# A change to a kernel

A Trainium2 kernel in raw Bass. Each change is traced through the code before it is run; then its result is given, and at the end why.

## The inputs

The reference program's inputs, by name, type and shape:

~~~text
x: float32 [4, 128, 128, 128]
L0_conv_ln0_g: float32 [128]
L0_conv_ln0_b: float32 [128]
L0_conv_ln1_g: float32 [128]
L0_conv_ln1_b: float32 [128]
L0_conv_ln2_g: float32 [128]
L0_conv_ln2_b: float32 [128]
L0_conv_W_out: float32 [128, 128]
L0_conv_W_whiten: float32 [128, 128]
L0_conv_W_key: float32 [512, 128]
L0_conv_W_recep: float32 [128, 128]
L0_conv_W_value: float32 [128, 512]
L0_ffn_W: float32 [128, 128]
L0_ffn_V: float32 [128, 128]
L0_ffn_gamma: float32 [128]
L0_ffn_beta: float32 [128]
~~~

## The kernel

This version passes the check below. Parts that the changes do not touch are left out, as marked.

~~~python
import concourse.bass as bass
from concourse import mybir
from contextlib import ExitStack
def metaformer_kernel(nc, x, ln0_g, ln0_b, ln1_g, ln1_b, ln2_g, ln2_b,
                      W_out, W_whiten, W_key, W_recep, W_value,
                      W_ffn, V_ffn, bn_gamma, bn_beta, out):
    f32, f32r, i32 = mybir.dt.float32, mybir.dt.float32r, mybir.dt.int32
    ALU, ACT, AX = mybir.AluOpType, mybir.ActivationFunctionType, mybir.AxisListType
    B, C, H, Wd = x.shape
    T = H * Wd
    N = 512
    NT = B * T // N
    TPB = T // N
    HB = W_key.shape[0] // C
    L = 32
    CPT = N // L
    NC = T // L
    BLK = N // C
# ... lines 19 to 23 left out
    LN_EPS = 1e-5
    KAPPA = (1.0 + LN_EPS) ** -0.5
    EPS0 = LN_EPS * 1e-6 / (1.0 + LN_EPS)
    x_d = x.rearrange("b c h w -> b c (h w)")
    out_d = out.rearrange("b c h w -> b c (h w)")
    xp_d = nc.dram_tensor("x_prime", (C, NT * N), f32, kind="Internal").ap()
    wx_d = nc.dram_tensor("w_x", (C, NT * N), f32, kind="Internal").ap()
    ctx = ExitStack()
    with ctx:
        def sb(name, cols, dt=f32, rows=C):
            return ctx.enter_context(nc.sbuf_tensor(name, [rows, cols], dt))
        def sem(name):
            return ctx.enter_context(nc.semaphore(name))
        def sems(name, n):
            return [sem(f"{name}{i}") for i in range(n)]
        ident = sb("ident", C)
        center = sb("center", C)
        neg_half = sb("neg_half", BLK)
        vecs = sb("vecs", 8)
        g1, b1, g2, b2, gamma, beta = (vecs[:, k:k + 1] for k in range(2, 8))
        ln0_rows = sb("ln0_rows", 2 * N)
        g0_row, b0_row = ln0_rows[:, 0:N], ln0_rows[:, N:2 * N]
        hid_bias = sb("hid_bias", HB + 1)
        key_hi, key_lo = sb("key_hi", HB * C, f32r), sb("key_lo", HB * C, f32r)
        rec_hi, rec_lo = sb("rec_hi", C, f32r), sb("rec_lo", C, f32r)
        wf_T = sb("wf_T", C)
        value_T = sb("value_T", HB * C)
        small_T = sb("small_T", 4 * C)
        out_T, rec_T, ffn_T, V_T = (small_T[:, k * C:(k + 1) * C] for k in range(4))
        y2_hi, y2_lo = sb("y2_hi", N, f32r), sb("y2_lo", N, f32r)
        wx_even = sb("wx_even", T)
        arena = sb("arena", 44 * N)
        wx_buf = [wx_even[:, :], arena[:, 0:T]]
        arena_at = [0]
        def tile(n=1):
            at = arena_at[0]
# ... lines 60 to 74 stand in the diff
        LNS = ("0", "1", "2", "e")
        st = {k: sb(f"st{k}", BLK * 6) for k in LNS}
        mv = {k: sb(f"mv{k}", BLK * 2) for k in LNS}
        veps = {k: sb(f"veps{k}", BLK) for k in LNS}
        rs = {k: sb(f"rs{k}", BLK) for k in LNS}
        shift0 = sb("shift0", BLK)
        bn_parts = sb("bn_parts", NT * 6)
        bn_mv = sb("bn_mv", 2)
        bn_small = sb("bn_small", 3)
        bn_scale = sb("bn_scale", 1)
        bn_bias = sb("bn_bias", 1)
        warm_y = sb("warm_y", NC)
        start_y = sb("start_y", NC)
        pre = sb("pre", NC)
        diff = pre
        agree = sb("agree", B)
        agree_all = sb("agree_all", 1)
# ... lines 92 to 98 stand in the diff
        wx_stored = sems("wx_stored", 2)
# ... lines 100 to 113 stand in the diff
        wx_back = sems("wx_back", 2)
        stage_in = sems("stage_in", 3)
        stage_out = sems("stage_out", 3)
        z_mm, pre_ok, y_ok = sems("z_mm", G), sems("pre_ok", G), sems("y_ok", G)
        start_ok, added, checked, checked_part, flag_mm, flag_part, flag_ok = (
            sem(n) for n in ("start_ok", "added", "checked", "checked_part", "flag_mm", "flag_part", "flag_ok"))
# ... lines 120 to 135 stand in the diff
        def wait(eng, s, count):
            if not isinstance(count, int) or count > 0:
                eng.wait_ge(s, count)
        def ring(base, m, size, each=16):
            return base * (each // size) + each * (m // size + 1)
        seq_wx = wx_even[:, 0:B * N].rearrange("c (b n) -> c b n", b=B)
        seq_xp = wx_even[:, B * N:2 * B * N].rearrange("c (b n) -> c b n", b=B)
        seq_y_buf = start_y[:, 0:B]
        seq_pre_buf = pre[:, 0:B]
        def blocks(ap):
            return ap.rearrange("p (j c) -> p j c", c=C)
        def by_block(buf):
            return buf[:, :].rearrange("p (j k) -> p j k", j=BLK)
        def per_token(ap):
            return ap.unsqueeze(2).to_broadcast([C, BLK, C])
        def by_step(buf):
            return buf.rearrange("p (t s c) -> p t s c", s=L, c=CPT)
        def group_of(buf, g, s):
            return by_step(buf)[:, g * GT:(g + 1) * GT, bass.ds(s, 1), :].rearrange("p t s c -> p (t s) c")
        def cols(ap):
            return ap.rearrange("p (t c) -> p t c", c=CPT)
        block = ctx.enter_context(nc.Block())
        @block.sync
        def _(sp):
            for k, v in enumerate((ln0_g, ln0_b, ln1_g, ln1_b, ln2_g, ln2_b, bn_gamma, bn_beta)):
                sp.dma_start(vecs[:, k:k + 1], v.rearrange("(c o) -> c o", o=1)).then_inc(weights_in, 16)
            for k, v in enumerate((ln0_g, ln0_b)):
                for j in range(BLK):
                    at = k * N + j * C
                    sp.dma_start(ln0_rows[:, at:at + C], v.partition_broadcast(C)).then_inc(weights_in, 16)
            sp.dma_start(hid[0][:, :].rearrange("p (j c) -> p j c", c=C),
                         W_key.rearrange("(j p) c -> p j c", p=C)).then_inc(weights_in, 16)
            sp.dma_start(hid[1][:, :], W_value).then_inc(weights_in, 16)
            for k, w in enumerate((W_out, W_recep, W_ffn, V_ffn)):
                sp.dma_start(hid[2][:, k * C:(k + 1) * C], w).then_inc(weights_in, 16)
# ... lines 171 to 186 stand in the diff
                if b == 2:
                    for s in wx_stored:
                        sp.wait_ge(s, 16 * TPB // 2)
                    sp.dma_start(wx_buf[0], wx_d[:, 0:T]).then_inc(wx_back[0], 16)
# ... lines 191 to 197 stand in the diff
            sp.wait_ge(bn_ok, NT)
            sp.dma_start(wx_buf[1], wx_d[:, T:2 * T]).then_inc(wx_back[1], 16)
            SW = 4 * N
            NS = NT // 4
            def stage_load(k):
                if k >= 3:
                    sp.wait_ge(stage_out[k % 3], 16 * (k // 3))
                sp.dma_start(stage[:, (k % 3) * SW:(k % 3 + 1) * SW], xp_d[:, k * SW:(k + 1) * SW])\
                  .then_inc(stage_in[k % 3], 16)
            stage_load(0)
            stage_load(1)
            for k in range(NS):
                if k + 2 < NS:
                    stage_load(k + 2)
                sp.wait_ge(added, 4 * (k + 1))
                b, col = k // (TPB // 4), k % (TPB // 4) * SW
                sp.dma_start(out_d[b, :, col:col + SW], stage[:, (k % 3) * SW:(k % 3 + 1) * SW])\
                  .then_inc(stage_out[k % 3], 16)
                if (k + 1) % (TPB // 4) == 0 and b + 2 < B:
                    sp.wait_ge(checked, b + 1)
                    sp.dma_start(wx_buf[b % 2], wx_d[:, (b + 2) * T:(b + 3) * T]).then_inc(wx_back[b % 2], 16)
            for s in range(3):
                sp.wait_ge(stage_out[s], 16 * ((NS - 1 - s) // 3 + 1))
            sp.wait_ge(flag_ok, 1)
            ok = sp.alloc_register("sp_ok")
            sp.reg_load(ok, agree_i[0:1, 0:1])
            with sp.If_eq(ok, 0):
                with sp.Fori(0, TPB) as t:
                    for dst, src in ((seq_wx, wx_d), (seq_xp, xp_d)):
                        sp.dma_start(dst, src.rearrange("c (b n) -> c b n", b=B)[:, :, bass.ds(t * N, N)])\
                          .then_inc(seq_in, 16)
                    sp.wait_ge(seq_add, (t + 1) * N)
                    sp.dma_start(out_d.rearrange("b c n -> c b n")[:, :, bass.ds(t * N, N)], seq_xp)\
                      .then_inc(seq_out, 16)
                    sp.wait_ge(seq_out, (t + 1) * 16)
                    sp.sem_inc(seq_free, 1)
            with sp.Else():
                sp.nop()
        @block.tensor
        def _(pe):
            pe.wait_ge(weights_in, 16 * PREP_DMAS)
# ... lines 239 to 245 stand in the diff
            pe.matmul(p_u[:, 0:C], center[:, :], ffn_T, start=True, stop=True)
            pe.matmul(p_ha[:, :], hid[3][:, 0:C], sg, start=True, stop=True)
            pe.matmul(p_hb[:, 0:C], hid[3][:, 0:C], rec_T, start=True, stop=True).then_inc(pe_prep, 1)
            pe.wait_ge(dve_prep, 10)
            for j in range(HB):
# ... lines 251 to 257 stand in the diff
                    mm = pe.transpose(bank[:, j * C:(j + 1) * C], tile[:, j * C:(j + 1) * C], ident[:, :])
                return mm
            def mm3(bank, hi, lo, m_hi, m_lo):
# ... lines 261 to 327 stand in the diff
            pe.wait_ge(bn_ok, NT)
            for b in range(B):
                done = b * (WARM + L)
                with pe.Fori(1, WARM) as w:
                    for g in range(G):
                        pe.wait_ge(y_ok[g], w + done)
                        v_y(g, warm_y[:, g * GC:(g + 1) * GC])
                pe.wait_ge(start_ok, 2 * b + 2)
                for g in range(G):
                    v_y(g, start_y[:, g * GC:(g + 1) * GC])
                with pe.Fori(1, L) as s:
                    for g in range(G):
# ... lines 340 to 342 left out
            pe.transpose(banks[2][0:1, 0:C], agree_all[:, :], ident[:, :]).then_inc(flag_mm, 1)
# ... lines 344 to 346 left out
            with pe.If_eq(ok, 0):
                pe.wait_ge(seq_zero, 1)
                pe.matmul(banks[3][:, 0:B], V_T, seq_y_buf, start=True, stop=True).then_inc(seq_z, 1)
                with pe.Fori(1, T) as k:
                    pe.wait_ge(seq_y, k)
                    pe.matmul(banks[3][:, 0:B], V_T, seq_y_buf, start=True, stop=True).then_inc(seq_z, 1)
            with pe.Else():
                pe.nop()
        @block.vector
        def _(dve):
            dve.wait_ge(pool_prep, 3)
            dve.wait_ge(weights_in, 16 * PREP_DMAS)
            dve.tensor_scalar(center[:, :], ident[:, :], -1.0 / C, None, ALU.add).then_inc(dve_prep, 1)
# ... lines 360 to 366 stand in the diff
            dve.tensor_copy(y1, p_ha[:, :]).then_inc(dve_prep, 1)
            dve.tensor_copy(gate[:, 0:C], p_hb[:, 0:C]).then_inc(dve_prep, 1)
            dve.tensor_scalar(y2, p_ha[:, :], g2, None, ALU.mult).then_inc(dve_prep, 1)
            dve.tensor_scalar(u[:, 0:C], p_hb[:, 0:C], g2, None, ALU.mult).then_inc(dve_prep, 1)
# ... lines 371 to 461 stand in the diff
            dve.wait_ge(bn_dve, 1)
            dve.tensor_scalar(bn_small[:, 0:1], bn_mv[:, 1:2], LN_EPS, None, ALU.add).then_inc(bn_dve, 1)
            dve.wait_ge(bn_pool, 1)
            dve.tensor_tensor(bn_scale[:, :], gamma, bn_small[:, 1:2], ALU.mult).then_inc(bn_dve, 1)
            dve.wait_ge(bn_dve, 3)
            dve.tensor_tensor(bn_small[:, 2:3], bn_mv[:, 0:1], bn_scale[:, :], ALU.mult).then_inc(bn_dve, 1)
            dve.wait_ge(bn_dve, 4)
            dve.tensor_tensor(bn_bias[:, :], beta, bn_small[:, 2:3], ALU.subtract).then_inc(bn_ready, 1)
            for b in range(B):
                buf = wx_buf[b % 2]
                done = b * (WARM - 1 + L)
                y_done = b * (WARM + L)
                def argument(g, s, count):
                    dve.wait_ge(z_mm[g], count)
                    dve.scalar_tensor_tensor(out=cols(pre[:, g * GC:(g + 1) * GC]), in0=group_of(buf, g, s),
                                             scalar=bn_scale[:, 0:1], in1=cols(banks[g][:, 0:GC]),
                                             op0=ALU.mult, op1=ALU.add).then_inc(pre_ok[g], 1)
                dve.wait_ge(bn_ready, 1)
                dve.wait_ge(wx_back[b % 2], 16 * (b // 2 + 1))
                with dve.Fori(1, WARM) as w:
                    for g in range(G):
                        argument(g, w + (L - WARM), w + done)
# ... lines 484 to 489 left out
                with dve.Fori(1, L) as s:
                    for g in range(G):
                        argument(g, s, s + done + WARM)
                for g in range(G):
                    dve.wait_ge(y_ok[g], y_done + WARM + L)
                dve.tensor_tensor(cols(diff[:, :]), by_step(buf)[:, :, L - 1, :], cols(warm_y[:, :]), ALU.subtract)\
                   .then_inc(checked_part, 1)
                dve.wait_ge(checked_part, 4 * b + 1)
                dve.tensor_tensor(diff[:, :], diff[:, :], diff[:, :], ALU.mult).then_inc(checked_part, 1)
# ... lines 499 to 506 left out
            dve.tensor_reduce(agree_f[:, :], banks[2][0:1, 0:C], AX.X, ALU.min).then_inc(flag_part, 1)
# ... lines 508 to 512 left out
            with dve.If_eq(ok, 0):
                dve.memset(seq_y_buf, 0.0).then_inc(seq_zero, 1)
                with dve.Fori(0, TPB) as t:
                    with dve.Fori(0, CPT) as c:
                        with dve.Fori(0, L) as s:
                            k = t * N + c * L + s
                            dve.wait_ge(seq_in, (t + 1) * 32)
                            dve.wait_ge(seq_z, k + 1)
                            dve.scalar_tensor_tensor(out=seq_pre_buf, in0=seq_wx[:, :, bass.ds(s * CPT + c, 1)]
                                                     .rearrange("p b o -> p (b o)"),
                                                     scalar=bn_scale[:, 0:1], in1=banks[3][:, 0:B],
                                                     op0=ALU.mult, op1=ALU.add).then_inc(seq_pre, 1)
                            dve.wait_ge(seq_y, k + 1)
                            at = seq_xp[:, :, bass.ds(c * L + s, 1)].rearrange("p b o -> p (b o)")
                            dve.tensor_tensor(at, at, seq_y_buf, ALU.add).then_inc(seq_add, 1)
            with dve.Else():
                dve.nop()
        @block.scalar
# ... lines 531 to 550 stand in the diff
                    for j in range(BLK):
# ... lines 552 to 585 stand in the diff
                buf = wx_buf[b % 2]
                done = b * (WARM - 1 + L)
                def state(g, dst, count):
                    act.wait_ge(pre_ok[g], count)
                    act.activation(dst, cols(pre[:, g * GC:(g + 1) * GC]), ACT.Sigmoid, bias=bn_bias[:, 0:1])\
                       .then_inc(y_ok[g], 1)
                act.wait_ge(wx_back[b % 2], 16 * (b // 2 + 1))
                if b:
                    act.wait_ge(checked, b)
                for g in range(G):
                    act.activation(cols(warm_y[:, g * GC:(g + 1) * GC]), group_of(buf, g, L - WARM), ACT.Sigmoid,
                                   bias=bn_bias[:, 0:1], scale=bn_scale[:, 0:1]).then_inc(y_ok[g], 1)
                with act.Fori(1, WARM) as w:
# ... lines 599 to 602 left out
                with act.Fori(1, L) as s:
# ... lines 604 to 608 left out
            with act.If_eq(ok, 0):
                with act.Fori(0, T) as k:
                    act.wait_ge(seq_pre, k + 1)
                    act.activation(seq_y_buf, seq_pre_buf, ACT.Sigmoid, bias=bn_bias[:, 0:1]).then_inc(seq_y, 1)
            with act.Else():
                act.nop()
        @block.gpsimd
        def _(pool):
            pool.memset(ident[:, :], 0.0).then_inc(pool_prep, 1)
            pool.memset(neg_half[:, :], -0.5).then_inc(pool_prep, 1)
            pool.wait_ge(pool_prep, 2)
            pool.affine_select(out=ident[:, :], in_=ident[:, :], compare_op=ALU.not_equal, fill=1.0,
                               base=0, pattern=[[-1, C]], channel_multiplier=1).then_inc(pool_prep, 1)
            pool.wait_ge(dve_prep, 15)
            def inv_root(k, readers, base, n):
                wait(pool, var_ok[k], base + n + 1)
                for s_ in readers:
# ... lines 626 to 652 stand in the diff
            for b in range(B):
                for g in range(G):
                    pool.wait_ge(y_ok[g], (b + 1) * (WARM + L))
                for t in range(TPB):
                    k = (b * TPB + t) // 4
                    if t % 4 == 0:
                        pool.wait_ge(stage_in[k % 3], 16 * (k // 3 + 1))
                    at = stage[:, ((k % 3) * 4 + t % 4) * N:((k % 3) * 4 + t % 4 + 1) * N]\
                        .rearrange("p (c s) -> p c s", s=L)
                    pool.tensor_tensor(at, at, wx_buf[b % 2][:, t * N:(t + 1) * N]
                                       .rearrange("p (s c) -> p c s", c=CPT), ALU.add).then_inc(added, 1)
_INS = ['x', 'L0_conv_ln0_g', 'L0_conv_ln0_b', 'L0_conv_ln1_g', 'L0_conv_ln1_b', 'L0_conv_ln2_g',
# ... lines 665 to 680 left out
~~~

## The check

Each version is built for the chip and then run in the instruction-level simulator with its race detector on. The run must end, and the outputs must be finite and agree with the reference within bounds. A version can fail by a data race, a semaphore race, a deadlock, NaN or inf, wrong values, a read of memory that it has not written, or a refusal by the build. The simulator fills memory that was never written with NaN and refuses most reads of bytes that still belong to an earlier tile.

## Change 1, to the kernel above

~~~diff
--- before.py
+++ after.py
@@ -60,15 +60,16 @@
             arena_at[0] += n
             return [arena[:, (at + k) * N:(at + k + 1) * N] for k in range(n)]
         x_in = tile(8)
-        (xn,), (xg,), (t0,), (u,), (t0_c,) = (tile() for _ in range(5))
+        (xn,), (xg,), (u,) = (tile() for _ in range(3))
+        t0, t1 = tile(2), tile(2)
         (sg,), (y1,), (gate,), (y2,) = (tile() for _ in range(4))
-        t1 = tile(4)
+        xt = tile(4)
         relu = tile(HB)
         hid = tile(HB)
         recep = tile(2)
-        (rkv,), (t2,) = tile(), tile()
+        (rkv,) = tile()
         xp = tile(2)
-        (un,), (un_c,) = tile(), tile()
+        (wn,) = tile()
         wx = tile(2)
         assert arena_at[0] <= 44
         stage = arena[:, T:T + 3 * 4 * N]
@@ -92,7 +93,8 @@
         agree_f = sb("agree_f", 1, rows=1)
         agree_i = sb("agree_i", 1, i32, rows=1)
         banks = [ctx.enter_context(nc.psum_tensor(f"bank{k}", [C, N], f32)) for k in range(8)]
-        p_x, p_t1, p_xp, p_u, p_ha, p_hb, p_kv, p_wx = banks
+        p_x, p_u, p_xp, p_wx, p_ha, p_hb, p_y2, p_kv = banks
+        p_hid = (p_hb, p_ha, p_y2, p_hb)
         weights_in, pool_prep, dve_prep, pe_prep = (sem(n) for n in ("weights_in", "pool_prep", "dve_prep", "pe_prep"))
         x_loaded = sems("x_loaded", 8)
         xp_stored = sems("xp_stored", 2)
@@ -100,14 +102,14 @@
         var_ok = {k: sem(f"var{k}_ok") for k in LNS}
         mv_part = {k: sem(f"mv{k}_part") for k in LNS}
         aggr_turn = sem("aggr_turn")
-        shift0_ok, u_ok, y2_ok, un_ok, gate_ok, y2_lo_ok, rkv_ok, t1_ok, xp_ok, bn_ok = (
-            sem(n) for n in ("shift0_ok", "u_ok", "y2_ok", "un_ok", "gate_ok", "y2_lo_ok", "rkv_ok", "t1_ok", "xp_ok", "bn_ok"))
+        shift0_ok, u_ok, y2_ok, wn_ok, y2_lo_ok, rkv_ok, t1_ok, xt_ok, bn_ok = (
+            sem(n) for n in ("shift0_ok", "u_ok", "y2_ok", "wn_ok", "y2_lo_ok", "rkv_ok", "t1_ok", "xt_ok", "bn_ok"))
         rs_ok = {k: sem(f"rs{k}_ok") for k in LNS}
-        xg_ok, t0_ok, t2_ok = (sem(n) for n in ("xg_ok", "t0_ok", "t2_ok"))
-        hid_ok, t0_c_ok, sg_ok, y1_ok, xn_ok, y2_hi_ok, un_c_ok, recep_ok, relu_ok, wx_ok = (
-            sem(n) for n in ("hid_ok", "t0_c_ok", "sg_ok", "y1_ok", "xn_ok", "y2_hi_ok", "un_c_ok", "recep_ok", "relu_ok", "wx_ok"))
-        x_tr, t1_tr, xp_tr, t0_tr, u_tr, y2_tr, un_tr = (
-            sem(n) for n in ("x_tr", "t1_tr", "xp_tr", "t0_tr", "u_tr", "y2_tr", "un_tr"))
+        xg_ok, t0_ok, gate_ok, xp_ok = (sem(n) for n in ("xg_ok", "t0_ok", "gate_ok", "xp_ok"))
+        hid_ok, sg_ok, y1_ok, xn_ok, y2_hi_ok, recep_ok, relu_ok, wx_ok = (
+            sem(n) for n in ("hid_ok", "sg_ok", "y1_ok", "xn_ok", "y2_hi_ok", "recep_ok", "relu_ok", "wx_ok"))
+        x_tr, t1_tr, xp_tr, u_tr, y2_tr, wn_tr = (
+            sem(n) for n in ("x_tr", "t1_tr", "xp_tr", "u_tr", "y2_tr", "wn_tr"))
         att_mm, rec_mm, hid_mm, kva_mm, kv_mm, wx_mm = (
             sem(n) for n in ("att_mm", "rec_mm", "hid_mm", "kva_mm", "kv_mm", "wx_mm"))
         bn_dve, bn_pool, bn_ready = sem("bn_dve"), sem("bn_pool"), sem("bn_ready")
@@ -120,16 +122,16 @@
         seq_in, seq_out, seq_free, seq_z, seq_pre, seq_y, seq_add, seq_zero = (
             sem(n) for n in ("seq_in", "seq_out", "seq_free", "seq_z", "seq_pre", "seq_y", "seq_add", "seq_zero"))
         PREP_DMAS = 8 + 2 * BLK + 7
-        LAG = 4
-        LOOP = (0, NT - 8)
-        PER_LOOP = range(7, 15)
+        LAG = 7
+        FIRST = LAG + 3
+        LOOP_END = (NT - FIRST) // 8 * 8
         def phase1(eng, step):
-            for i in range(PER_LOOP[0]):
+            for i in range(FIRST):
                 step(0, i)
-            with eng.Fori(LOOP[0], LOOP[1] - 7, 8) as base:
-                for m in PER_LOOP:
+            with eng.Fori(0, LOOP_END - 7, 8) as base:
+                for m in range(FIRST, FIRST + 8):
                     step(base, m)
-            for i in range(LOOP[1] + PER_LOOP[0], NT + LAG):
+            for i in range(FIRST + LOOP_END, NT + LAG):
                 step(0, i)
         def live(base, n):
             return not isinstance(base, int) or 0 <= base + n < NT
@@ -171,16 +173,17 @@
             sp.dma_start(hid[3][:, 0:C], W_whiten).then_inc(weights_in, 16)
             def load_and_store(b, base, m):
                 if live(base, m - 8):
-                    wait(sp, xp_ok, base + m - 7)
+                    wait(sp, xt_ok, base + m - 7)
                 if live(base, m):
                     col = (base + m - b * TPB) * N
                     sp.dma_start(x_in[m % 8], x_d[b, :, bass.ds(col, N)]).then_inc(x_loaded[m % 8], 16)
-                if live(base, m - 8):
-                    sp.dma_start(xp_d[:, bass.ds((base + m - 8) * N, N)], xp[m % 2]).then_inc(xp_stored[m % 2], 16)
-                if live(base, m - 9):
-                    wait(sp, wx_ok, base + m - 8)
-                    sp.dma_start(wx_d[:, bass.ds((base + m - 9) * N, N)], wx[(m - 9) % 2])\
-                      .then_inc(wx_stored[(m - 9) % 2], 16)
+                if live(base, m - 10):
+                    wait(sp, xp_ok, base + m - 9)
+                    sp.dma_start(xp_d[:, bass.ds((base + m - 10) * N, N)], xp[m % 2]).then_inc(xp_stored[m % 2], 16)
+                if live(base, m - 12):
+                    wait(sp, wx_ok, base + m - 11)
+                    sp.dma_start(wx_d[:, bass.ds((base + m - 12) * N, N)], wx[m % 2])\
+                      .then_inc(wx_stored[m % 2], 16)
             for m in range(16):
                 load_and_store(0, 0, m)
             for b in range(B):
@@ -191,7 +194,7 @@
                 with sp.Fori(max(b * TPB, 16), (b + 1) * TPB - 7, 8) as base:
                     for m in range(8):
                         load_and_store(b, base, m)
-            for m in range(NT, NT + 9):
+            for m in range(NT, NT + 12):
                 load_and_store(B - 1, 0, m)
             for s in xp_stored + wx_stored:
                 sp.wait_ge(s, 16 * NT // 2)
@@ -239,7 +242,7 @@
             pe.wait_ge(pool_prep, 3)
             for j in range(HB):
                 pe.transpose(p_x[:, j * C:(j + 1) * C], hid[0][:, j * C:(j + 1) * C], ident[:, :])
-                pe.transpose(p_t1[:, j * C:(j + 1) * C], hid[1][:, j * C:(j + 1) * C], ident[:, :])
+                pe.transpose(p_y2[:, j * C:(j + 1) * C], hid[1][:, j * C:(j + 1) * C], ident[:, :])
                 mm = pe.transpose(p_xp[:, j * C:(j + 1) * C], hid[2][:, j * C:(j + 1) * C], ident[:, :])
             mm.then_inc(pe_prep, 1)
             pe.wait_ge(dve_prep, 5)
@@ -251,7 +254,7 @@
                 pe.matmul(p_kv[:, j:j + 1], y1[:, j * C:(j + 1) * C], b2, start=True, stop=True)
             pe.matmul(p_kv[:, HB:HB + 1], gate[:, 0:C], b2, start=True, stop=True)
             pe.matmul(p_x[:, :], center[:, :], y2, start=True, stop=True)
-            pe.matmul(p_t1[:, 0:C], center[:, :], u[:, 0:C], start=True, stop=True).then_inc(pe_prep, 1)
+            pe.matmul(p_y2[:, 0:C], center[:, :], u[:, 0:C], start=True, stop=True).then_inc(pe_prep, 1)
             pe.wait_ge(dve_prep, 15)
             def turn(bank, tile):
                 for j in range(BLK):
@@ -261,67 +264,72 @@
                 pe.matmul(bank, lo, m_hi, start=True, stop=False)
                 pe.matmul(bank, hi, m_lo, start=False, stop=False)
                 return pe.matmul(bank, hi, m_hi, start=False, stop=True)
+            def mm_tokens(bank, tile, weights):
+                for j in range(BLK):
+                    mm = pe.matmul(bank[:, j * C:(j + 1) * C], tile[:, j * C:(j + 1) * C], weights,
+                                   start=True, stop=True)
+                return mm
             def step(base, m):
-                n0, n1, n2, n3, n4 = (m - k for k in range(5))
+                n0, n1, n2, n3, n4, n5, n6 = (m - k for k in range(7))
+                def hidden(j):
+                    mm3(p_hid[j][:, :], key_hi[:, j * C:(j + 1) * C], key_lo[:, j * C:(j + 1) * C],
+                        y2_hi[:, :], y2_lo[:, :]).then_inc(hid_mm, 1)
+                def value(second):
+                    for j in range(2 * second, 2 * second + 2):
+                        wait(pe, hid_ok, 4 * (base + n4) + j + 1)
+                        mm = pe.matmul(p_kv[:, :], value_T[:, j * C:(j + 1) * C], hid[j],
+                                       start=(j == 0), stop=(j == HB - 1))
+                    mm.then_inc(kv_mm if second else kva_mm, 1)
                 if live(base, n0):
                     wait(pe, x_loaded[n0 % 8], ring(base, n0, 8))
                     wait(pe, xn_ok, base + n0)
                     turn(p_x, x_in[n0 % 8]).then_inc(x_tr, 1)
+                if live(base, n3):
+                    wait(pe, y2_ok, base + n3 + 1)
+                    wait(pe, relu_ok, 4 * (base + n3) - 1)
+                    turn(p_y2, y2).then_inc(y2_tr, 1)
+                if live(base, n2):
+                    wait(pe, gate_ok, base + n2 + 1)
+                    mm_tokens(p_u, gate, out_T).then_inc(att_mm, 1)
+                if live(base, n4):
+                    wait(pe, rkv_ok, base + n4)
+                    value(0)
+                if live(base, n5):
+                    wait(pe, xp_ok, base + n5 + 1)
+                    wait(pe, wx_ok, base + n5 - 1)
+                    turn(p_xp, xp[n5 % 2]).then_inc(xp_tr, 1)
+                if live(base, n4):
+                    value(1)
+                if live(base, n3):
+                    wait(pe, y2_hi_ok, base + n3 + 1)
+                    wait(pe, y2_lo_ok, base + n3 + 1)
+                    mm3(p_ha[:, :], rec_hi[:, :], rec_lo[:, :], y2_hi[:, :], y2_lo[:, :]).then_inc(rec_mm, 1)
+                    wait(pe, relu_ok, 4 * (base + n3))
+                    hidden(0)
+                if live(base, n1):
+                    wait(pe, u_ok, base + n1 + 1)
+                    wait(pe, t1_ok, base + n1)
+                    turn(p_u, u).then_inc(u_tr, 1)
                 if live(base, n2):
                     wait(pe, t1_ok, base + n2 + 1)
-                    wait(pe, y2_lo_ok, base + n2)
-                    turn(p_t1, t1[n2 % 4]).then_inc(t1_tr, 1)
-                if live(base, n4):
-                    wait(pe, xp_ok, base + n4 + 1)
-                    wait(pe, un_c_ok, base + n4)
-                    turn(p_xp, xp[n4 % 2]).then_inc(xp_tr, 1)
-                def value(second):
-                    for j in range(2 * second, 2 * second + 2):
-                        wait(pe, hid_ok, 4 * (base + n3) + j + 1)
-                        mm = pe.matmul(p_kv[:, :], value_T[:, j * C:(j + 1) * C], hid[j],
-                                       start=(j == 0), stop=(j == HB - 1))
-                    mm.then_inc(kv_mm if second else kva_mm, 1)
-                if live(base, n3):
-                    wait(pe, rkv_ok, base + n3)
-                    value(0)
-                if live(base, n1):
-                    wait(pe, t0_ok, base + n1 + 1)
-                    wait(pe, t1_ok, base + n1)
-                    turn(p_u, t0).then_inc(t0_tr, 1)
-                    wait(pe, u_ok, base + n1 + 1)
-                    wait(pe, t0_c_ok, base + n1 + 1)
-                    turn(p_u, u).then_inc(u_tr, 1)
-                if live(base, n3):
-                    value(1)
-                if live(base, n2):
-                    wait(pe, y2_ok, base + n2 + 1)
-                    turn(p_t1, y2).then_inc(y2_tr, 1)
-                if live(base, n1):
-                    wait(pe, gate_ok, base + n1 + 1)
-                    pe.matmul(p_u[:, :], out_T, gate, start=True, stop=True).then_inc(att_mm, 1)
-                if live(base, n4):
-                    wait(pe, un_ok, base + n4 + 1)
-                    turn(p_xp, un).then_inc(un_tr, 1)
-                def hidden(blocks):
-                    for j in blocks:
-                        if j == 1:
-                            wait(pe, recep_ok, base + n2 + 1)
-                        if j >= 2:
-                            wait(pe, relu_ok, 4 * (base + n2) + j - 1)
-                        mm3((p_hb, p_ha)[j % 2][:, :], key_hi[:, j * C:(j + 1) * C], key_lo[:, j * C:(j + 1) * C],
-                            y2_hi[:, :], y2_lo[:, :]).then_inc(hid_mm, 1)
-                if live(base, n2):
-                    wait(pe, y2_hi_ok, base + n2 + 1)
-                    wait(pe, y2_lo_ok, base + n2 + 1)
-                    wait(pe, relu_ok, 4 * (base + n2))
-                    mm3(p_ha[:, :], rec_hi[:, :], rec_lo[:, :], y2_hi[:, :], y2_lo[:, :]).then_inc(rec_mm, 1)
-                    hidden((0, 1))
-                if live(base, n4):
-                    wait(pe, un_c_ok, base + n4 + 1)
-                    wait(pe, wx_ok, base + n4)
-                    pe.matmul(p_wx[:, :], wf_T[:, :], un_c, start=True, stop=True).then_inc(wx_mm, 1)
-                if live(base, n2):
-                    hidden((2, 3))
+                    wait(pe, wn_ok, base + n2 - 3)
+                    turn(p_wx, t1[n2 % 2]).then_inc(t1_tr, 1)
+                if live(base, n3):
+                    wait(pe, recep_ok, base + n3 + 1)
+                    hidden(1)
+                    hidden(2)
+                if live(base, n6):
+                    wait(pe, wn_ok, base + n6 + 1)
+                    if live(base, n5):
+                        wait(pe, mv_part["e"], 2 * (base + n5) + 1)
+                    turn(p_xp, wn).then_inc(wn_tr, 1)
+                if live(base, n3):
+                    wait(pe, relu_ok, 4 * (base + n3) + 1)
+                    hidden(3)
+                if live(base, n5):
+                    if live(base, n2):
+                        wait(pe, xt_ok, base + n2 + 1)
+                    mm_tokens(p_wx, xp[n5 % 2], wf_T[:, :]).then_inc(wx_mm, 1)
             phase1(pe, step)
             def v_y(g, y):
                 pe.matmul(banks[g][:, 0:GC], V_T, y, start=True, stop=True).then_inc(z_mm[g], 1)
@@ -360,7 +368,7 @@
             dve.tensor_scalar(g0_row, g0_row, KAPPA, None, ALU.mult).then_inc(dve_prep, 1)
             dve.wait_ge(pe_prep, 1)
             dve.tensor_copy(sg, p_x[:, :]).then_inc(dve_prep, 1)
-            dve.tensor_copy(value_T[:, :], p_t1[:, :]).then_inc(dve_prep, 1)
+            dve.tensor_scalar(value_T[:, :], p_y2[:, :], 2.0, None, ALU.mult).then_inc(dve_prep, 1)
             dve.tensor_copy(small_T[:, :], p_xp[:, :]).then_inc(dve_prep, 1)
             dve.wait_ge(pe_prep, 2)
             dve.tensor_copy(wf_T[:, :], p_u[:, 0:C]).then_inc(dve_prep, 1)
@@ -371,91 +379,102 @@
             dve.wait_ge(pe_prep, 3)
             dve.tensor_copy(hid_bias[:, :], p_kv[:, 0:HB + 1]).then_inc(dve_prep, 1)
             dve.tensor_copy(key_hi[:, :], p_x[:, :]).then_inc(dve_prep, 1)
-            dve.tensor_copy(rec_hi[:, :], p_t1[:, 0:C]).then_inc(dve_prep, 1)
+            dve.tensor_copy(rec_hi[:, :], p_y2[:, 0:C]).then_inc(dve_prep, 1)
             dve.wait_ge(dve_prep, 13)
             dve.tensor_tensor(key_lo[:, :], p_x[:, :], key_hi[:, :].bitcast(f32), ALU.subtract).then_inc(dve_prep, 1)
-            dve.tensor_tensor(rec_lo[:, :], p_t1[:, 0:C], rec_hi[:, :].bitcast(f32), ALU.subtract).then_inc(dve_prep, 1)
-            def token_stats(k, tile, eps, base, n):
+            dve.tensor_tensor(rec_lo[:, :], p_y2[:, 0:C], rec_hi[:, :].bitcast(f32), ALU.subtract).then_inc(dve_prep, 1)
+            def sums(k, tile, base, n):
                 wait(dve, mv_part[k], 2 * (base + n))
                 for j in range(BLK):
                     s_ = dve.bn_stats(st[k][:, 6 * j:6 * j + 6], tile[:, j * C:(j + 1) * C])
                 s_.then_inc(mv_part[k], 1)
+            def mean_var(k, base, n):
                 wait(dve, mv_part[k], 2 * (base + n) + 1)
+                wait(dve, var_ok[k], base + n)
                 dve.sem_inc(aggr_turn, 1)
                 for j in range(BLK):
                     s_ = dve.bn_aggr(mv[k][:, 2 * j:2 * j + 2], st[k][:, 6 * j:6 * j + 6])
                 s_.then_inc(mv_part[k], 1)
+            def add_eps(k, eps, base, n):
                 wait(dve, mv_part[k], 2 * (base + n) + 2)
                 wait(dve, rs_ok[k], base + n)
                 dve.tensor_scalar(veps[k][:, :], by_block(mv[k])[:, :, 1], eps, None, ALU.add).then_inc(var_ok[k], 1)
-            def scale_tokens(dst, k, bank):
-                return dve.tensor_tensor(blocks(dst), blocks(bank[:, :]), per_token(rs[k][:, :]), ALU.mult)
+            def scale_tokens(dst, k, src):
+                return dve.tensor_tensor(blocks(dst), blocks(src), per_token(rs[k][:, :]), ALU.mult)
             def step(base, m):
-                n0, n1, n2, n3, n4 = (m - k for k in range(5))
-                if live(base, n1):
-                    wait(dve, rs_ok["1"], base + n1 + 1)
-                    wait(dve, u_tr, base + n1)
-                    for j in range(BLK):
-                        s_ = dve.tensor_scalar(u[:, j * C:(j + 1) * C], t0[:, j * C:(j + 1) * C],
-                                               mv["1"][:, 2 * j:2 * j + 1], rs["1"][:, j:j + 1],
-                                               ALU.subtract, ALU.mult)
-                    s_.then_inc(u_ok, 1)
+                n0, n1, n2, n3, n4, n5, n6, n7 = (m - k for k in range(8))
                 if live(base, n0):
                     wait(dve, x_tr, base + n0 + 1)
+                    sums("0", p_x, base, n0)
                     wait(dve, shift0_ok, base + n0)
-                    token_stats("0", p_x, EPS0, base, n0)
-                if live(base, n2):
-                    wait(dve, t1_tr, base + n2 + 1)
-                    token_stats("2", p_t1, LN_EPS, base, n2)
+                    mean_var("0", base, n0)
+                    add_eps("0", EPS0, base, n0)
+                if live(base, n2):
+                    wait(dve, att_mm, base + n2 + 1)
+                    wait(dve, t1_tr, base + n2 - 1)
+                    wait(dve, y2_ok, base + n2 - 1)
+                    dve.tensor_tensor(t1[n2 % 2], p_u[:, :], t0[n2 % 2], ALU.add).then_inc(t1_ok, 1)
+                if live(base, n6):
+                    wait(dve, rs_ok["e"], base + n6 + 1)
+                    wait(dve, wx_mm, base + n6 + 1)
+                    wait(dve, wn_tr, base + n6)
+                    scale_tokens(wn, "e", p_wx[:, :]).then_inc(wn_ok, 1)
                 if live(base, n0):
                     wait(dve, rs_ok["0"], base + n0 + 1)
                     wait(dve, xn_ok, base + n0)
                     dve.scalar_tensor_tensor(out=shift0[:, :], in0=by_block(mv["0"])[:, :, 0], scalar=-1.0,
                                              in1=rs["0"][:, :], op0=ALU.mult, op1=ALU.mult).then_inc(shift0_ok, 1)
+                if live(base, n2):
+                    wait(dve, t1_ok, base + n2 + 1)
+                    sums("2", t1[n2 % 2], base, n2)
+                if live(base, n3):
+                    wait(dve, y2_hi_ok, base + n3 + 1)
+                    wait(dve, hid_mm, 4 * (base + n3))
+                    dve.tensor_tensor(y2_lo[:, :], p_y2[:, :], y2_hi[:, :].bitcast(f32), ALU.subtract)\
+                       .then_inc(y2_lo_ok, 1)
+                if live(base, n2):
+                    mean_var("2", base, n2)
+                if live(base, n1):
+                    wait(dve, rs_ok["1"], base + n1 + 1)
+                    wait(dve, u_tr, base + n1)
+                    for j in range(BLK):
+                        s_ = dve.tensor_scalar(u[:, j * C:(j + 1) * C], t0[n1 % 2][:, j * C:(j + 1) * C],
+                                               mv["1"][:, 2 * j:2 * j + 1], rs["1"][:, j:j + 1],
+                                               ALU.subtract, ALU.mult)
+                    s_.then_inc(u_ok, 1)
+                if live(base, n5):
+                    wait(dve, xp_tr, base + n5 + 1)
+                    sums("e", p_xp, base, n5)
                 if live(base, n4):
-                    wait(dve, xp_tr, base + n4 + 1)
-                    token_stats("e", p_xp, LN_EPS, base, n4)
+                    wait(dve, kv_mm, base + n4 + 1)
+                    wait(dve, recep_ok, base + n4 + 1)
+                    wait(dve, xp_ok, base + n4)
+                    dve.tensor_tensor(rkv, p_kv[:, :], recep[n4 % 2], ALU.mult).then_inc(rkv_ok, 1)
+                if live(base, n2):
+                    add_eps("2", LN_EPS, base, n2)
+                if live(base, n5):
+                    mean_var("e", base, n5)
+                if live(base, n2):
+                    wait(dve, t1_tr, base + n2 + 1)
+                    wait(dve, xp_ok, base + n2 - 3)
+                    dve.scalar_tensor_tensor(out=xt[n2 % 4], in0=p_wx[:, :], scalar=2.0, in1=x_in[n2 % 8],
+                                             op0=ALU.mult, op1=ALU.add).then_inc(xt_ok, 1)
+                if live(base, n0):
+                    wait(dve, t0_ok, base + n0 + 1)
+                    sums("1", t0[n0 % 2], base, n0)
+                if live(base, n7):
+                    wait(dve, wx_ok, base + n7 + 1)
+                    dve.bn_stats(bn_parts[:, bass.ds((base + n7) * 6, 6)], wx[n7 % 2]).then_inc(bn_ok, 1)
+                if live(base, n5):
+                    add_eps("e", LN_EPS, base, n5)
                 if live(base, n2):
                     wait(dve, rs_ok["2"], base + n2 + 1)
                     wait(dve, y2_tr, base + n2)
-                    scale_tokens(y2, "2", p_t1).then_inc(y2_ok, 1)
-                if live(base, n1):
-                    wait(dve, sg_ok, base + n1 + 1)
-                    wait(dve, y1_ok, base + n1 + 1)
-                    wait(dve, att_mm, base + n1)
-                    dve.tensor_tensor(gate, y1, sg, ALU.mult).then_inc(gate_ok, 1)
-                if live(base, n4):
-                    wait(dve, rs_ok["e"], base + n4 + 1)
-                    wait(dve, un_tr, base + n4)
-                    scale_tokens(un, "e", p_xp).then_inc(un_ok, 1)
-                if live(base, n2):
-                    wait(dve, y2_hi_ok, base + n2 + 1)
-                    wait(dve, hid_mm, 4 * (base + n2))
-                    dve.tensor_tensor(y2_lo[:, :], p_t1[:, :], y2_hi[:, :].bitcast(f32), ALU.subtract)\
-                       .then_inc(y2_lo_ok, 1)
-                if live(base, n3):
-                    wait(dve, kv_mm, base + n3 + 1)
-                    wait(dve, recep_ok, base + n3 + 1)
-                    wait(dve, t2_ok, base + n3)
-                    dve.tensor_tensor(rkv, p_kv[:, :], recep[n3 % 2], ALU.mult).then_inc(rkv_ok, 1)
-                if live(base, n1):
-                    wait(dve, att_mm, base + n1 + 1)
-                    wait(dve, t0_c_ok, base + n1 + 1)
-                    wait(dve, t2_ok, base + n1 - 3)
-                    dve.tensor_tensor(t1[n1 % 4], p_u[:, :], t0_c, ALU.add).then_inc(t1_ok, 1)
+                    scale_tokens(y2, "2", t1[n2 % 2]).then_inc(y2_ok, 1)
                 if live(base, n0):
-                    wait(dve, t0_ok, base + n0 + 1)
                     wait(dve, u_ok, base + n0)
-                    token_stats("1", t0, LN_EPS, base, n0)
-                if live(base, n3):
-                    wait(dve, t2_ok, base + n3 + 1)
-                    wait(dve, xp_stored[n3 % 2], ring(base, n3 - 2, 2))
-                    wait(dve, xp_tr, base + n3 - 1)
-                    dve.scalar_tensor_tensor(out=xp[n3 % 2], in0=t2, scalar=2.0, in1=x_in[n3 % 8],
-                                             op0=ALU.mult, op1=ALU.add).then_inc(xp_ok, 1)
-                if live(base, n4):
-                    wait(dve, wx_ok, base + n4 + 1)
-                    dve.bn_stats(bn_parts[:, bass.ds((base + n4) * 6, 6)], wx[n4 % 2]).then_inc(bn_ok, 1)
+                    mean_var("1", base, n0)
+                    add_eps("1", LN_EPS, base, n0)
             phase1(dve, step)
             dve.wait_ge(bn_ok, NT)
             dve.bn_aggr(bn_mv[:, :], bn_parts[:, :]).then_inc(bn_dve, 1)
@@ -531,20 +550,22 @@
         def _(act):
             act.wait_ge(dve_prep, 15)
             def step(base, m):
-                n0, n1, n2, n3, n4 = (m - k for k in range(5))
-                if live(base, n3):
-                    for j in range(HB):
+                n0, n1, _, n3, _, _, n6 = (m - k for k in range(7))
+                def relus(blocks_):
+                    for j in blocks_:
+                        wait(act, hid_mm, 4 * (base + n3) + j + 1)
+                        wait(act, hid_ok, 4 * (base + n3) - 3 + j)
+                        act.activation(relu[j], p_hid[j][:, :], ACT.Relu,
+                                       bias=hid_bias[:, j:j + 1]).then_inc(relu_ok, 1)
+                def squares(blocks_):
+                    for j in blocks_:
                         wait(act, relu_ok, 4 * (base + n3) + j + 1)
                         wait(act, kva_mm if j < 2 else kv_mm, base + n3)
                         act.activation(hid[j], relu[j], ACT.Square).then_inc(hid_ok, 1)
-                if live(base, n1):
-                    wait(act, t0_tr, base + n1 + 1)
-                    wait(act, t1_ok, base + n1)
-                    act.activation(t0_c, p_u[:, :], ACT.Copy).then_inc(t0_c_ok, 1)
-                    wait(act, u_tr, base + n1 + 1)
-                    wait(act, gate_ok, base + n1)
-                    act.activation(sg, p_u[:, :], ACT.Sigmoid, bias=b1, scale=g1).then_inc(sg_ok, 1)
-                    act.activation(y1, p_u[:, :], ACT.Identity, bias=b1, scale=g1).then_inc(y1_ok, 1)
+                if live(base, n3):
+                    wait(act, y2_tr, base + n3 + 1)
+                    wait(act, hid_mm, 4 * (base + n3))
+                    act.activation(y2_hi[:, :], p_y2[:, :], ACT.Copy).then_inc(y2_hi_ok, 1)
                 if live(base, n0):
                     wait(act, shift0_ok, base + n0 + 1)
                     wait(act, xg_ok, base + n0)
@@ -552,34 +573,29 @@
                         s_ = act.activation(xn[:, j * C:(j + 1) * C], p_x[:, j * C:(j + 1) * C], ACT.Identity,
                                             bias=shift0[:, j:j + 1], scale=rs["0"][:, j:j + 1])
                     s_.then_inc(xn_ok, 1)
-                if live(base, n2):
-                    wait(act, y2_tr, base + n2 + 1)
-                    wait(act, hid_mm, 4 * (base + n2))
-                    act.activation(y2_hi[:, :], p_t1[:, :], ACT.Copy).then_inc(y2_hi_ok, 1)
-                if live(base, n4):
-                    wait(act, un_tr, base + n4 + 1)
-                    wait(act, wx_mm, base + n4)
-                    act.activation(un_c, p_xp[:, :], ACT.Copy).then_inc(un_c_ok, 1)
-                def relus(blocks_):
-                    for j in blocks_:
-                        wait(act, hid_mm, 4 * (base + n2) + j + 1)
-                        wait(act, hid_ok, 4 * (base + n2) - 3 + j)
-                        act.activation(relu[j], (p_hb, p_ha)[j % 2][:, :], ACT.Relu, bias=hid_bias[:, j:j + 1])\
-                           .then_inc(relu_ok, 1)
-                if live(base, n2):
-                    wait(act, rec_mm, base + n2 + 1)
-                    wait(act, rkv_ok, base + n2 - 1)
-                    act.activation(recep[n2 % 2], p_ha[:, :], ACT.Sigmoid, bias=hid_bias[:, HB:HB + 1])\
+                if live(base, n3):
+                    wait(act, rec_mm, base + n3 + 1)
+                    wait(act, rkv_ok, base + n3 - 1)
+                    act.activation(recep[n3 % 2], p_ha[:, :], ACT.Sigmoid, bias=hid_bias[:, HB:HB + 1])\
                        .then_inc(recep_ok, 1)
-                    relus((0, 1))
-                if live(base, n4):
-                    wait(act, wx_mm, base + n4 + 1)
-                    wait(act, wx_stored[n4 % 2], ring(base, n4 - 2, 2))
-                    wait(act, bn_ok, base + n4 - 1)
-                    act.activation(wx[n4 % 2].rearrange("p (s c) -> p c s", c=CPT),
-                                   p_wx[:, :].rearrange("p (c s) -> p c s", s=L), ACT.Copy).then_inc(wx_ok, 1)
-                if live(base, n2):
-                    relus((2, 3))
+                    relus((0,))
+                if live(base, n1):
+                    wait(act, u_tr, base + n1 + 1)
+                    wait(act, gate_ok, base + n1)
+                    act.activation(sg, p_u[:, :], ACT.Sigmoid, bias=b1, scale=g1).then_inc(sg_ok, 1)
+                    act.activation(y1, p_u[:, :], ACT.Identity, bias=b1, scale=g1).then_inc(y1_ok, 1)
+                if live(base, n3):
+                    relus((1, 2))
+                if live(base, n6):
+                    wait(act, wn_tr, base + n6 + 1)
+                    wait(act, wx_stored[n6 % 2], ring(base, n6 - 2, 2))
+                    wait(act, bn_ok, base + n6 - 1)
+                    act.activation(wx[n6 % 2].rearrange("p (s c) -> p c s", c=CPT),
+                                   p_xp[:, :].rearrange("p (c s) -> p c s", s=L), ACT.Copy).then_inc(wx_ok, 1)
+                if live(base, n3):
+                    squares((0, 1, 2))
+                    relus((3,))
+                    squares((3,))
             phase1(act, step)
             act.wait_ge(bn_ready, 1)
             for b in range(B):
@@ -626,27 +642,34 @@
                     wait(pool, s_, base + n)
                 pool.tensor_tensor(rs[k][:, :], veps[k][:, :], neg_half[:, :], ALU.pow).then_inc(rs_ok[k], 1)
             def step(base, m):
-                n0, n1, n2, n3, n4 = (m - k for k in range(5))
+                n0, n1, n2, _, n4, n5 = (m - k for k in range(6))
                 if live(base, n0):
                     inv_root("0", (xn_ok,), base, n0)
-                if live(base, n2):
-                    inv_root("2", (y2_ok,), base, n2)
-                if live(base, n4):
-                    inv_root("e", (un_ok,), base, n4)
+                if live(base, n1):
+                    inv_root("1", (u_ok,), base, n1)
                 if live(base, n0):
                     wait(pool, xn_ok, base + n0 + 1)
                     wait(pool, t0_ok, base + n0)
                     pool.tensor_tensor(xg, xn, g0_row, ALU.mult).then_inc(xg_ok, 1)
                     wait(pool, xg_ok, base + n0 + 1)
-                    wait(pool, t0_tr, base + n0)
-                    wait(pool, u_ok, base + n0)
-                    pool.tensor_tensor(t0, xg, b0_row, ALU.add).then_inc(t0_ok, 1)
-                if live(base, n3):
-                    wait(pool, rkv_ok, base + n3 + 1)
-                    wait(pool, xp_ok, base + n3)
-                    pool.tensor_tensor(t2, rkv, t1[n3 % 4], ALU.add).then_inc(t2_ok, 1)
-                if live(base, n0):
-                    inv_root("1", (u_ok,), base, n0)
+                    wait(pool, t1_ok, base + n0 - 1)
+                    wait(pool, u_ok, base + n0 - 1)
+                    pool.tensor_tensor(t0[n0 % 2], xg, b0_row, ALU.add).then_inc(t0_ok, 1)
+                if live(base, n4):
+                    wait(pool, rkv_ok, base + n4 + 1)
+                    wait(pool, xt_ok, base + n4 + 1)
+                    wait(pool, xp_stored[n4 % 2], ring(base, n4 - 2, 2))
+                    wait(pool, wx_mm, base + n4 - 1)
+                    pool.tensor_tensor(xp[n4 % 2], rkv, xt[n4 % 4], ALU.add).then_inc(xp_ok, 1)
+                if live(base, n2):
+                    inv_root("2", (y2_ok,), base, n2)
+                if live(base, n1):
+                    wait(pool, sg_ok, base + n1 + 1)
+                    wait(pool, y1_ok, base + n1 + 1)
+                    wait(pool, att_mm, base + n1)
+                    pool.tensor_tensor(gate, y1, sg, ALU.mult).then_inc(gate_ok, 1)
+                if live(base, n5):
+                    inv_root("e", (wn_ok,), base, n5)
             phase1(pool, step)
             pool.wait_ge(bn_dve, 2)
             pool.tensor_tensor(bn_small[:, 1:2], bn_small[:, 0:1], neg_half[:, 0:1], ALU.pow).then_inc(bn_pool, 1)
~~~

### Trace

1. Hunks in order.
 - Arena: `t0`, `t1` become two slots, `xt = tile(4)` and `wn` are new; `t0_c`, `t2`, `un`, `un_c` go.
 - Banks are renamed: p_x 0, p_u 1, p_xp 2, p_wx 3, p_ha 4, p_hb 5, p_y2 6, p_kv 7; `p_hid` maps hidden blocks to hb, ha, y2, hb.
 - Semaphores are renamed to match.
 - `LAG = 7`, `FIRST = 10`, new `LOOP_END`.
 - SP: load waits on `xt_ok`, xp store at m-10, wx store at m-12.
 - PE prep uses p_y2; PE step is rewritten with `mm_tokens`.
 - DVE: `value_T` doubled, stats split into `sums`, `mean_var`, `add_eps`, step rewritten.
 - ACT and Pool steps are rewritten; Pool now makes `gate` and `xp`.

2. Space and names. Tiles add to 8+3+4+4+4+4+4+2+1+2+1+2 = 39, within `arena_at[0] <= 44`. Unpack counts: PE 7 names from range(7), DVE 8 from range(8), ACT 7 from 7, Pool 6 from 6. The removed names have no printed user left; the omitted lines all lie outside phase 1.

3. Loop bounds. Take NT = 64: LOOP_END = 54//8*8 = 48, bases 0..40, m 10..17, so tiles 10..57; the tail starts at 58 and ends at 70. Every tile index occurs once. In the loop n7 is at least 3 and n0 at most 57, so `live` returning True for a symbolic base is right. Tail: n7 reaches 63, the last `bn_ok`. SP tail `range(NT, NT + 12)` reaches m-12 = 63.

4. Is the algebra kept? Old: xp = 2(rkv + t1) + x. New: `value_T` times 2.0 gives 2·rkv, and xt = 2·t1 + x. `mm_tokens(p_u, gate, out_T)` has gate [channel, token] as stationary operand, so the result is [token, channel], matching token-major `t0`. `t1` is turned into p_wx before xt, so xt is channel-major like `x_in` and rkv. For the last norm, `mm_tokens(xp, wf_T)` gives token-major rows, `scale_tokens` applies the per-token root, and the turn gives channel-major wx. The mean is not subtracted, but `wf_T` is `center` times `ffn_T`, and a per-token factor commutes with that product. Values agree.

5. Bank p_u. At step m PE writes att for n2 after `gate_ok` n2+1; Pool makes gate after `sg_ok` and `y1_ok`, the only readers of the turned u. DVE reads for `t1` under `att_mm`. Then `turn(p_u, u)` for n1 waits `t1_ok` n1, which is tile n2. Ordered.

6. Bank p_xp. Turn of xp n5 waits `wx_ok` n5-1, meaning tile m-7, the previous step's wn. The wn turn waits `mv_part["e"]` 2·n5+1, the sums of n5. Question at the head: at m=6 xp 1 overwrites xp 0, no wn turn stands between, and `wx_ok` 0 is skipped. Has `sums("e")` of tile 0 finished? `xp_ok` 2 needs Pool's xp 1, which needs `rkv_ok` 2. DVE issues rkv 1 in step 5 after `sums("e")` 0 of step 5, and the Trainium skill's PSUM page calls the VectorE queue strict FIFO. `sums` itself marks four bn_stats by the last one. The read is covered. Tail: without n5, `wn_ok` already implies the sums of n6.

7. Bank p_wx. t1 turn waits `wn_ok` n2-3 = m-5, the wn of tile m-6, which is last step's wx product. The wx product waits `xt_ok` n2+1. At m=3, turn of t1 1 could meet xt 0 still reading: `t1_ok` 2 comes from DVE step 3, after xt 0 in step 2 on the same queue. At m = NT+2, n2 is dead, but n6 is live and PE has waited `wn_ok` n6+1 just above. Both ends close.

8. Banks p_y2, p_ha, p_hb. y2 turn waits `relu_ok` 4·n3-1, so relu 0, 1, 2 of the previous tile are read. That covers p_y2 (relu 2) and p_ha (relu 1). `hidden(0)` waits 4·n3, covering p_hb's relu 3. `hidden(1)` waits `recep_ok`; `hidden(2)` overwrites p_y2 after `y2_hi_ok` and `y2_lo_ok`; `hidden(3)` waits `relu_ok` 4·n3+1. ACT and DVE never read p_y2 together, since `y2_lo` waits `y2_hi_ok`. p_kv: `rkv_ok` n4 precedes value(0). p_x: `xn_ok` n0 precedes the turn, and xn follows shift0, after DVE's sums.

9. SBUF reuse.
 - t0[n0%2]: last users of tile n0-2 are u and t1; Pool waits `t1_ok` and `u_ok` n0-1.
 - t1: `t1_tr` and `y2_ok` n2-1.
 - xt, four slots: `xp_ok` n2-3, exactly tile n2-4.
 - xp: `xp_stored` ring(n4-2) = 16·(n4//2), and `wx_mm` n4-1, issued after the xp turn.
 - wx: `wx_stored`, `bn_ok` n6-1.
 - recep: `rkv_ok` n3-1. rkv: `xp_ok` n4. wn: `wn_tr` n6. gate: `att_mm` n1. sg and y1: `gate_ok` n1.
 - x_in: a new load waits `xt_ok` m-7, tile m-8, the last reader.
 - mv: `mean_var` now waits `var_ok` n; mv 0 also `shift0_ok`, mv 1 also `u_ok`.
 - rs: each inv_root waits its readers; for "0", `xn_ok` follows shift0.
 Each count names the tile that frees the slot.

10. Deadlock. One middle step in a possible order: PE x turn; DVE stats 0; Pool roots 0 and 1; PE y2 turn and att (gate from Pool's step m-1); DVE t1, wn (root e and `wx_mm` from m-1), shift0; ACT y2_hi, xn; DVE y2_lo; PE value(0), xp turn, value(1), rec, hidden(0); DVE u; PE u turn, t1 turn; Pool t0; DVE sums e, rkv, eps 2, xt, sums 1; ACT recep, relu 0, sg, y1; PE hidden 1, 2, wn turn, hidden 3; ACT relus, wx, squares; PE wx product; Pool xp, root 2, gate; DVE y2, stats 1; Pool root e. `t0` needs `t1_ok` m-1, DVE's t1 of this step, placed earlier: no cycle. Pool's xp sits before root 2, but its rkv and xt come before DVE's wait on `rs_ok["2"]`.

11. SP in the order. Pool's xp at step m needs the store of tile m-6, issued at SP step m+4, behind a load wanting xt of tile m-4, done at DVE step m-2. ACT's wx of tile m-6 needs the store of m-8, also SP step m+4. Nothing circular. At b=2 SP waits for TPB wx stores with 2·TPB-12 issued. One store per parity is in flight, so no wait mixes two transfers.

12. Operands. `t1` and `xt` each take one PSUM and one SBUF input; `wn` likewise; `bn_stats` reads fp32 PSUM. Pool's `gate`, `xp`, `t0` are all SBUF, as the PSUM page requires. `mm_tokens` writes four disjoint column blocks, each a complete group, so clearing the bank's bits loses nothing. value(0) and value(1) share p_kv with no other start there between them.

13. Prep. p_y2 is overwritten after `dve_prep` 10, past the `value_T` read; the count of increments is unchanged. After phase 1, `bn_ok` NT lies downstream of every bank use and of every compute use of the arena; for the last xp and wx stores SP waits itself.

14. Weighing: no fault was found. The riskiest access is the turn of xp into p_xp over the previous tile at the head, closed by `wait(pe, xp_ok, base + n5 + 1)` through `rkv_ok` and DVE's order. The remaining risk is a detector stricter about such implied orders. The forecast is a pass.

Verdict before the run: it passes the check (chance of passing: 86 in 100).

### Result

The version failed with a data race.

~~~text
PsumBankConflict: PSUM bank conflict (core 0): PE WRITE(bank2) and the earlier Activation READ(bank2) both use PSUM bank 2, partitions 0-31, and nothing orders them: the earlier instruction is Activation instruction #2175 and engine PE is only synchronized with Activation instructions through #2174.
Prior Instruction I-7345 : ACT Activation wait:S[bn_ok]>=125 out=[dt.float32@arena_set+18944:[[22528, 128], [1, 16], [16, 32]]] in=[dt.float32@bank2_set:[[512, 128], [1, 512]], 0, 1, 0] func=ActivationFunctionType.Copy  update:S[wx_ok]++1
Current Instruction I-3039 :  PE Matmult wait:S[wn_ok]>=128 out=[dt.float32@bank2_set:[[512, 128], [1, 128]]] in=[dt.float32@ident_set:[[128, 128], [1, 128]], dt.float32@arena_set+18432:[[22528, 128], [1, 128]]] start_tensor_calc=True stop_tensor_calc=True is_transpose=True tile_size=(128, 128) tile_position=(0, 0) 
~~~

## Trying a fix

The PE write waits `wn_ok` >= 128, so it is `turn(p_xp, wn)` for n6 = 127 at m = 133. The earlier Activation read waits `bn_ok` >= 125, so it is the `wx` copy for n6 = 126, which raises `wx_ok` to 127. Both use bank 2, `p_xp`. In earlier steps the turn of `xp` waits `wx_ok` n5-1, the same count as n6, before the `wn` turn. At m = 133 n5 = 128 is dead, so that wait disappears, while `wn_ok` orders DVE only. Step 6 checked this tail for the sums and left out the ACT reader. The change's placement of that wait under n5 set this off. The `wn` turn needs its own `wx_ok` n6 wait, inside the n6 branch, where it lives as long as the write. The `p_wx` and `p_u` tails show no such gap.

~~~diff
--- before.py
+++ after.py
@@ -321,4 +321,5 @@
                 if live(base, n6):
                     wait(pe, wn_ok, base + n6 + 1)
+                    wait(pe, wx_ok, base + n6)
                     if live(base, n5):
                         wait(pe, mv_part["e"], 2 * (base + n5) + 1)
~~~

At m = 133 the new wait asks `wx_ok` >= 127, exactly the copy named in the message. At n6 = 0 the helper emits nothing, and while n5 lives the count was already awaited. The copy of tile 126 depends on its own turn, on the store of tile 124 and on `bn_ok` >= 125, none behind this write, so no cycle arises. No space or semaphore is added. The remaining risk is a fault in phase 2 or in values that the race hid. Chance of passing: 90 in 100.

The patched version passed the check.

The pass confirms that `wait(pe, wx_ok, base + n6)` is enough for the check; the patched version was not run on a chip. It cures the fault: in the last `wn` turn it asks for a copy that nothing else covered, and elsewhere it repeats a count already held, so nothing legal is given up. "`wn_ok` orders DVE only" is false: DVE's earlier `wait(dve, wx_ok, base + n7 + 1)` carries ACT's copies through tile 125, one short.

## Why change 1 failed

The deciding rule is in the Trainium skill's PSUM page: a PE write and an ACT read of one bank and quadrant must be ordered. That page says the chip does not arbitrate: an overlap raises `PSUM_COLLISION` and mostly corrupts the read.

The old kernel kept `wait(pe, un_c_ok, base + n4)` under the same `live(base, n4)` as `turn(p_xp, un)`, so guard and write ended together.

The trace in hindsight. Step 6 stopped short at its last sentence, which is true but not enough: "Tail: without n5, `wn_ok` already implies the sums of n6." The claim concerns DVE's read of the turned xp, but the bank's last reader there is ACT, copying the previous turned `wn`. Step 6 had itself stated the xp turn's `wx_ok` wait, and did not ask what remained when `live(base, n5)` goes false. Putting m = NT + 5 into the printed lines gives n6 = NT - 1, no xp turn, a last `wx_ok` wait of NT - 2, and a needed count of NT - 1.

Step 3 picked NT = 64 and listed only which tiles run; the message implies 128, and the gap is the same for both. Step 7 walked one tail step of `p_wx`, but the tail of `p_xp` was never walked wait by wait, although the bounds were known. Step 14 named the head of `p_xp` as the riskiest access; the fault was on the same bank at the tail, and the forecast of a pass was wrong.

To carry over. When a software pipeline lets two stages share a PSUM bank or another buffer, and one stage's wait also guards the other's write, walk the drain steps where the guarding stage is no longer live, and recount which reads its last wait covered.
